# A change to a kernel

A Trainium2 kernel in raw Bass. Each change is traced through the code before it is run; then its result is given, and at the end why.

## The inputs

From the reference program:

~~~python
kernel_name = 'mk_xattn_ffn_d2_seqx_r4_d37f6e'
~~~

The reference program's inputs, by name, type and shape:

~~~text
x: float32 [8, 512, 256]
ctx_1024: float32 [8, 512, 256]
L0_xattn_ig_kernel: float32 [768, 4]
L0_xattn_ig_bias: float32 [4]
L0_xattn_fg_kernel: float32 [768, 4]
L0_xattn_fg_bias: float32 [4]
L0_xattn_outnorm_weight: float32 [4, 64]
L0_ffn_w1: float32 [256, 1024]
L0_ffn_b1: float32 [1024]
L0_ffn_w2: float32 [1024, 256]
L0_ffn_b2: float32 [256]
L1_xattn_W_Query: float32 [256, 1024]
L1_xattn_W_Key: float32 [256, 1024]
L1_xattn_W_Value: float32 [256, 1024]
L1_xattn_W_Output: float32 [1024, 256]
L1_xattn_B_Query: float32 [1024]
L1_xattn_B_Key: float32 [1024]
L1_xattn_B_Value: float32 [1024]
L1_xattn_B_Output: float32 [256]
L1_ffn_gate_w: float32 [8, 256]
L1_ffn_w1: float32 [8, 256, 256]
L1_ffn_w2: float32 [8, 256, 256]
~~~

## The kernel

This version passes the check below. Parts that the changes do not touch are left out, as marked.

~~~python
from contextlib import ExitStack
import concourse.bass as bass
from concourse import mybir
F32 = mybir.dt.float32
BF16 = mybir.dt.bfloat16
I32 = mybir.dt.int32
U32 = mybir.dt.uint32
ALU = mybir.AluOpType
ACT = mybir.ActivationFunctionType
AX = mybir.AxisListType
ds = bass.ds
P = 128
B, S, D = 8, 512, 256
N = B * S
TPB = S // P
NT = N // P
DC = D // P
MH, MD = 4, 64
F = 1024
FC = F // P
AH, AD = 16, 64
HP = AH // 2
# ... lines 23 to 30 left out
def sems(ctx, nc, phase, names):
    return {n: ctx.enter_context(nc.semaphore(f"{phase}_{n}")) for n in names.split()}
def wait_apart(eng, sem, value):
    eng.wait_ge(sem, value)
    eng.nop(nofuse=True)
def norm_batch_dve(dve, s, i, x_all, tmp, wait_free):
    for t in range(TPB):
        ins = dve.bn_stats(tmp["stats"][:, t, :], x_all[:, ds(i * TPB + t, 1), :].rearrange("p a d -> p (a d)"))
# ... lines 39 to 41 left out
        ins = dve.bn_aggr(tmp["mv"][:, t, :], tmp["stats"][:, t, :])
    ins.then_inc(s["mv"], 1)
    dve.wait_ge(s["mv"], i + 1)
    dve.tensor_scalar(tmp["ve"][:, :], tmp["mv"][:, :, 1], LN_EPS, None, ALU.add).then_inc(s["ve"], 1)
# ... lines 46 to 48 left out
        ins = dve.tensor_scalar(tmp["xn"][:, t, :], x_all[:, ds(i * TPB + t, 1), :].rearrange("p a d -> p (a d)"),
                                tmp["mv"][:, t, 0:1], tmp["rstd"][:, t:t + 1], ALU.subtract, ALU.mult)
# ... lines 51 to 57 left out
def allocator(ctx, nc, phase):
    def sb(name, shape, dt):
        return ctx.enter_context(nc.sbuf_tensor(f"{phase}_{name}", shape, dt))
    return sb
def setup(nc, c, x, x_all):
    with ExitStack() as ctx:
        s = sems(ctx, nc, "st", "x zero fill")
        with nc.Block() as block:
            @block.sync
            def _(sp):
                xv = x.rearrange("b (t p) d -> p (b t) d", p=P)
                for i in range(B):
                    sp.dma_start(x_all[:, i * TPB:(i + 1) * TPB, :], xv[:, i * TPB:(i + 1) * TPB, :]).then_inc(s["x"], 16)
                sp.wait_ge(s["x"], 16 * B)
# ... lines 72 to 96 left out
def mlstm(nc, c, x_all, ctxT_all, ctx_in, ig_kernel, ig_bias, fg_kernel, fg_bias, outnorm):
    OFF = [0, 512, 896, 1152]
    LEN = [S - P * t for t in range(TPB)]
    PACK = sum(LEN)
    GW = 36
    with ExitStack() as ctx:
        sb = allocator(ctx, nc, "ml")
        tmp = norm_tmp(sb)
        ctx_s = sb("ctx", [P, TPB, D], F32)
        qT = sb("qT", [P, DC, S], F32)
        kT = sb("kT", [P, DC, S], F32)
# ... lines 108 to 130 left out
        ps = ctx.enter_context(nc.psum_tensor("ml_ps", [P, 8, 512], F32))
        C_BANK, M_BANK, H_BANK, ROW_BANK, TURN_BANK = 0, 3, 4, 5, 6
        s = sems(ctx, nc, "ml", "w wset gw ctx vaug stats mv ve rstd xn xn_turned ctx_turned qT kT ctxT gates rows "
                 "act_rows cols_ps cols m_ps d_in d_exp d_masked c_ps c pv hT h_turned hs fin fin_pow")
        ident = c["ident"]
# ... lines 136 to 138 left out
        with nc.Block() as block:
            @block.sync
            def _(sp):
# ... lines 142 to 148 left out
                sp.dma_start(w_row[:, :], row.broadcast_to([P, D])).then_inc(s["w"], 16)
                with sp.Fori(1, B) as i:
                    sp.wait_ge(s["ctx_turned"], i)
                    sp.wait_ge(s["vaug"], i)
                    sp.dma_start(ctx_s[:, :, :], cv[ds(i, 1)].rearrange("a p t d -> p (a t) d")).then_inc(s["ctx"], 16)
            @block.gpsimd
            def _(pool):
                pool.memset(gbias[:, :], 0.0).then_inc(s["wset"], 1)
                pool.memset(vaug[:, :, :, MD:MD + 1], 1.0)
                with pool.Fori(0, B) as i:
                    norm_batch_pool(pool, s, i, tmp, c["minus_half"])
                    wait_apart(pool, s["ctx"], 16 * i + 16)
                    wait_apart(pool, s["pv"], MH * i + 1)
                    pool.tensor_copy(vaug[:, :, :, 0:MD],
                                     ctx_s[:, :, :].rearrange("p t (h d) -> p t h d", h=MH)).then_inc(s["vaug"], 1)
                    wait_apart(pool, s["kT"], i + 1)
                    pool.tensor_copy(ctxT_all[:, :, ds(i * S, S)], kT[:, :, :]).then_inc(s["ctxT"], 1)
# ... lines 166 to 175 left out
            def _(pe):
                def gate_maps(i):
                    pe.wait_ge(s["cols"], i + 1)
                    pe.wait_ge(s["qT"], i + 1)
                    pe.wait_ge(s["kT"], i + 1)
# ... lines 181 to 188 left out
                def scores(i, h):
                    pe.wait_ge(s["c"], MH * i + h + 1)
                    lo = MD * (h % 2)
                    for t in range(TPB):
                        bank, at = (t, 0) if t < 3 else (2, LEN[2])
# ... lines 194 to 196 left out
                def values(i, h):
                    pe.wait_ge(s["c"], MH * i + h + 2)
                    pe.wait_ge(s["hT"], MH * i + h + 1)
                    for t in range(TPB):
                        ins = pe.matmul(ps[0:MD + 1, H_BANK, P * t:S], vaug[:, t, h, :], C[:, OFF[t]:OFF[t] + LEN[t]],
                                        start=t == 0, stop=t == TPB - 1, skip_group_check=True)
                    ins.then_inc(s["pv"], 1)
# ... lines 204 to 249 left out
            def _(act):
                with act.Fori(0, B) as i:
# ... lines 252 to 255 left out
                    ins.then_inc(s["qT"], 1)
# ... lines 257 to 260 left out
                    ins.then_inc(s["kT"], 1)
                    act.wait_ge(s["rows"], 8 * i + 3)
                    act.activation(efg[:, :], absf[:, :], ACT.Exp, scale=-1.0).then_inc(s["act_rows"], 1)
                    act.wait_ge(s["act_rows"], 3 * i + 1)
                    act.activation(lfg[:, :], efg[:, :], ACT.Ln, bias=1.0).then_inc(s["act_rows"], 1)
                    act.wait_ge(s["rows"], 8 * i + 8)
                    act.wait_ge(s["cols_ps"], i + 1)
                    act.activation(floor[:, :], logmax[:, :], ACT.Exp, scale=-1.0).then_inc(s["act_rows"], 1)
                    for h in range(MH + 1):
                        if h < MH:
                            act.wait_ge(s["d_in"], MH * i + h + 2)
                            act.activation(Dm[:, h % 2, :], Dm[:, h % 2, :], ACT.Exp, scale=-1.0).then_inc(s["d_exp"], 1)
                        if h:
                            act.wait_ge(s["pv"], MH * i + h + 1)
                            act.wait_ge(s["h_turned"], MH * i + h)
                            act.copy(hT[:, :], ps[0:MD + 1, H_BANK, :]).then_inc(s["hT"], 1)
            @block.vector
            def _(dve):
# ... lines 279 to 283 left out
                for half in range(2):
                    src = gk_in[:, :, MH * half:MH * half + MH]
                    dst = gate_w[:, :, 32 * half:32 * half + MH]
                    dve.tensor_copy(dst[:, 0:DC, :], src[:, 0:DC, :]).then_inc(s["gw"], 1)
                    dve.tensor_tensor(dst[:, DC:2 * DC, :], src[:, DC:2 * DC, :], src[:, 2 * DC:3 * DC, :],
                                      ALU.add).then_inc(s["gw"], 1)
# ... lines 290 to 297 left out
                def weigh(i, h):
                    dve.wait_ge(s["c_ps"], MH * i + h + 2)
                    dve.wait_ge(s["d_masked"], TPB * (MH * i + h + 1))
                    dve.wait_ge(s["pv"], MH * i + h + 1)
                    for bank in range(3):
                        lo, n = OFF[bank], (LEN[bank] if bank < 2 else LEN[2] + LEN[3])
# ... lines 304 to 311 left out
                with dve.Fori(0, B) as i:
                    norm_batch_dve(dve, s, i, x_all, tmp, lambda: dve.wait_ge(s["xn_turned"], i + 1))
# ... lines 314 to 349 left out
                    fin(dve.scalar_tensor_tensor(out=nrm[:, 0, :], in0=total, scalar=-1.0, in1=total, op0=ALU.mult,
                                                 op1=ALU.max), 1)
                    fin(dve.tensor_tensor(n0, n0, cols[:, 1, :, :].rearrange("p t h -> p h t"), ALU.max), 2)
                    fin(dve.tensor_scalar(nrm[:, 1, :], nrm[:, 0, :], MIX_EPS, None, ALU.add), 3)
                    fin(dve.reciprocal(nrm[:, 2, :], nrm[:, 1, :]), 4)
                    fin(dve.tensor_tensor(hw[:, :, :], hv, wide(2), ALU.mult), 5)
                    fin(dve.tensor_reduce(nrm[:, 3, :], hw[:, :, :], AX.X, ALU.add), 6)
                    fin(dve.tensor_scalar(nrm[:, 4, :], nrm[:, 3, :], 1.0 / MD, None, ALU.mult), 7)
                    fin(dve.tensor_tensor(hw[:, :, :], hw[:, :, :], wide(4), ALU.subtract), 8)
                    fin(dve.tensor_tensor(sq[:, :, :], hw[:, :, :], hw[:, :, :], ALU.mult), 9)
                    fin(dve.tensor_reduce(nrm[:, 5, :], sq[:, :, :], AX.X, ALU.add), 10)
                    fin(dve.tensor_scalar(nrm[:, 6, :], nrm[:, 5, :], 1.0 / MD, MIX_EPS, ALU.mult, ALU.add), 11)
                    dve.wait_ge(s["fin_pow"], i + 1)
                    fin(dve.tensor_tensor(hw[:, :, :], hw[:, :, :], wide(7), ALU.mult), 12)
                    for h in range(MH):
                        ins = dve.tensor_tensor(
                            hw[:, h * TPB:(h + 1) * TPB, :], hw[:, h * TPB:(h + 1) * TPB, :],
                            w_row[:, MD * h:MD * h + MD].rearrange("p (a d) -> p a d", a=1).broadcast_to([P, TPB, MD]),
                            ALU.mult)
                    fin(ins, 13)
                    for h in range(MH):
                        xv = x_all[:, ds(i * TPB, TPB), MD * h:MD * h + MD]
                        ins = dve.tensor_tensor(xv, xv, hw[:, h * TPB:(h + 1) * TPB, :], ALU.add)
                    fin(ins, 14)
def norm_and_turn(nc, c, phase, x_all, xnT_all, rows=None):
    with ExitStack() as ctx:
        sb = allocator(ctx, nc, phase)
        tmp = norm_tmp(sb)
        ps = ctx.enter_context(nc.psum_tensor(f"{phase}_ps", [P, DC, 512], F32))
        s = sems(ctx, nc, phase, "stats mv ve rstd xn turned out stored")
        FREE_AT_START = "turned stored out".split()
        with nc.Block() as block:
            @block.gpsimd
            def _(pool):
                with pool.Fori(0, B) as i:
                    norm_batch_pool(pool, s, i, tmp, c["minus_half"])
            @block.vector
            def _(dve):
                for name in FREE_AT_START:
                    dve.sem_inc(s[name], 1)
                with dve.Fori(0, B) as i:
                    def wait_free():
                        dve.wait_ge(s["turned"], i + 1)
                        if rows is not None:
                            dve.wait_ge(s["stored"], 16 * i + 1)
                    norm_batch_dve(dve, s, i, x_all, tmp, wait_free)
            @block.tensor
            def _(pe):
                with pe.Fori(0, B) as i:
                    pe.wait_ge(s["xn"], i + 1)
                    pe.wait_ge(s["out"], i + 1)
                    for k in range(DC):
                        for t in range(TPB):
                            ins = pe.transpose(ps[:, k, P * t:P * t + P], tmp["xn"][:, t, P * k:P * k + P],
                                               c["ident"][:, :])
                    ins.then_inc(s["turned"], 1)
            @block.scalar
            def _(act):
                with act.Fori(0, B) as i:
                    act.wait_ge(s["turned"], i + 2)
                    for k in range(DC):
                        ins = act.copy(xnT_all[:, k, ds(i * S, S)], ps[:, k, :])
                    ins.then_inc(s["out"], 1)
            if rows is not None:
                @block.sync
                def _(sp):
                    rv = rows.rearrange("(b t p) d -> b p t d", p=P, t=TPB)
                    with sp.Fori(0, B) as i:
                        sp.wait_ge(s["xn"], i + 1)
                        sp.dma_start(rv[ds(i, 1), :, :, 0:D].rearrange("a p t d -> p (a t) d"),
                                     tmp["xn"][:, :, :]).then_inc(s["stored"], 16)
                    sp.wait_ge(s["stored"], 16 * B + 1)
def mlp(nc, c, x_all, xnT_all, w1, b1, w2, b2):
    with ExitStack() as ctx:
        sb = allocator(ctx, nc, "mlp")
        w1_s = sb("w1", [P, DC, F], F32)
        w2_s = sb("w2", [P, FC, D], F32)
        b1_s = sb("b1", [P, FC], F32)
        b2_s = sb("b2", [P, D], F32)
        hT = sb("hT", [P, FC, S], F32)
        ps = ctx.enter_context(nc.psum_tensor("mlp_ps", [P, 8, 512], F32))
        s = sems(ctx, nc, "mlp", "w h_ps hT y_ps y b")
        FREE_AT_START = "y y_ps".split()
        with nc.Block() as block:
            @block.sync
            def _(sp):
                sp.dma_start(w1_s[:, :, :], w1.rearrange("(c p) f -> p c f", p=P)).then_inc(s["w"], 16)
                sp.dma_start(w2_s[:, :, :], w2.rearrange("(c p) d -> p c d", p=P)).then_inc(s["w"], 16)
                sp.dma_start(b1_s[:, :], b1.rearrange("(c p) -> p c", p=P), allow_slow_non_contiguous=True).then_inc(s["w"], 16)
                sp.dma_start(b2_s[:, :], b2.rearrange("(a d) -> a d", a=1).broadcast_to([P, D])).then_inc(s["w"], 16)
            @block.tensor
            def _(pe):
                pe.wait_ge(s["w"], 64)
                with pe.Fori(0, B) as i:
                    for f in range(FC):
                        if f >= 4:
                            pe.wait_ge(s["hT"], FC * i + f - 3)
                        for k in range(DC):
                            ins = pe.matmul(ps[:, f % 4, :], w1_s[:, k, P * f:P * f + P], xnT_all[:, k, ds(i * S, S)],
                                            start=k == 0, stop=k == DC - 1)
                        ins.then_inc(s["h_ps"], 1)
                    pe.wait_ge(s["y"], TPB * i + 1)
                    pe.wait_ge(s["hT"], FC * i + FC)
                    for t in range(TPB):
                        for f in range(FC):
                            ins = pe.matmul(ps[:, 4 + t, 0:D], hT[:, f, P * t:P * t + P], w2_s[:, f, :],
                                            start=f == 0, stop=f == FC - 1)
                        ins.then_inc(s["y_ps"], 1)
            @block.scalar
            def _(act):
                act.wait_ge(s["w"], 64)
                with act.Fori(0, B) as i:
                    act.wait_ge(s["y_ps"], TPB * i + 1)
                    for f in range(FC):
                        act.wait_ge(s["h_ps"], FC * i + f + 1)
                        act.activation(hT[:, f, :], ps[:, f % 4, :], ACT.Gelu, bias=b1_s[:, f:f + 1]).then_inc(s["hT"], 1)
            @block.vector
            def _(dve):
                for name in FREE_AT_START:
                    dve.sem_inc(s[name], 1)
                dve.wait_ge(s["w"], 64)
                with dve.Fori(0, B) as i:
                    for t in range(TPB):
                        dve.wait_ge(s["y_ps"], TPB * i + t + 2)
                        xv = x_all[:, ds(i * TPB + t, 1), :].rearrange("p a d -> p (a d)")
                        dve.tensor_tensor(xv, ps[:, 4 + t, 0:D], xv, ALU.add).then_inc(s["y"], 1)
                    dve.wait_ge(s["y"], TPB * i + TPB + 1)
                    for t in range(TPB):
                        xv = x_all[:, ds(i * TPB + t, 1), :].rearrange("p a d -> p (a d)")
                        ins = dve.tensor_tensor(xv, xv, b2_s[:, :], ALU.add)
                    ins.then_inc(s["b"], 1)
# ... lines 481 to 630 stand in the diff
                                           ALU.mult, ALU.mult).then_inc(s["pn"], 1)
                every_unit(pool, body)
# ... lines 633 to 687 stand in the diff
def router(nc, c, xnT_all, gate_w, rows, prob, final, idx_get, idx_put, valid):
    with ExitStack() as ctx:
        sb = allocator(ctx, nc, "ro")
        gw = sb("gw", [E, D], F32)
        gT = sb("gT", [P, DC, E], F32)
        lT = sb("lT", [E, S], F32)
        lg = sb("lg", [P, NT, E], F32)
        red = sb("red", [P, 3, NT], F32)
        pair_a = sb("pair_a", [P, NT, E, E], F32)
        pair_b = sb("pair_b", [P, NT, E, E], F32)
        before = sb("before", [P, NT, E], F32)
        rank = sb("rank", [P, NT, E], F32)
        sel = sb("sel", [P, NT, E], F32)
        key = sb("key", [P, NT, E], F32)
        t1 = sb("t1", [P, NT, E], F32)
        t2 = sb("t2", [P, NT, E], F32)
        cnt = sb("cnt", [P, E], F32)
        cnt_b = sb("cnt_b", [P, E], BF16)
        T = sb("T", [P, E], F32)
        cand = sb("cand", [P, E], F32)
        step = sb("step", [P, E], F32)
        mask_b = sb("mask_b", [P, NT, E], BF16)
        tot = sb("tot", [P, E, NT], F32)
        offs = sb("offs", [P, E, NT + 1], F32)
        pos = sb("pos", [P, NT, E], F32)
        need = sb("need", [P, E], F32)
        chunk = sb("chunk", [P, NT, E], F32)
        slot = sb("slot", [P, NT, E], F32)
        is_chunk = sb("is_chunk", [P, NT, CT], F32)
        onehot = sb("onehot", [P, 2, NT, P], BF16)
        rhs = sb("rhs", [P, 2, NT, 3, CT], BF16)
# ... lines 719 to 721 left out
        ps = ctx.enter_context(nc.psum_tensor("ro_ps", [P, 4, 512], F32))
        s = sems(ctx, nc, "ro", "gw gT_ps gT l_ps lT lt_ps lg v ones_mm pre_mm prob exp slot_ps built")
# ... lines 724 to 732 left out
        with nc.Block() as block:
            @block.sync
            def _(sp):
                sp.dma_start(gw[:, :], gate_w).then_inc(s["gw"], 16)
                sp.wait_ge(s["prob"], 1)
                with nc.allow_non_contiguous_dma("8 probabilities per row"):
                    sp.dma_start(rows.rearrange("(t p) d -> p t d", p=P)[:, :, D:ROW], prob[:, :, :]).then_inc(s["gw"], 16)
                sp.wait_ge(s["gw"], 32)
            @block.scalar
            def _(act):
                act.wait_ge(s["v"], 2)
                act.activation(flat(lg), flat(lg), ACT.Exp).then_inc(s["exp"], 1)
            @block.tensor
            def _(pe):
                pe.wait_ge(s["gw"], 16)
                for k in range(DC):
                    ins = pe.transpose(ps[:, 0, E * k:E * k + E], gw[:, P * k:P * k + P], c["ident"][0:E, 0:E])
                ins.then_inc(s["gT_ps"], 1)
                pe.wait_ge(s["gT"], 1)
                with pe.Fori(0, B) as i:
                    pe.wait_ge(s["lT"], i + 1)
                    for k in range(DC):
                        ins = pe.matmul(ps[0:E, 1, :], gT[:, k, :], xnT_all[:, k, ds(i * S, S)], start=k == 0,
# ... lines 756 to 759 left out
                    for t in range(TPB):
                        ins = pe.transpose(ps[:, 2, t * E:t * E + E], lT[:, P * t:P * t + P],
                                           c["ident"][0:E, 0:E])
# ... lines 763 to 779 left out
            def _(dve):
# ... lines 781 to 789 left out
                with dve.Fori(0, B) as i:
# ... lines 791 to 793 left out
                    dve.tensor_copy(lg[:, ds(i * TPB, TPB), :],
                                    ps[:, 2, 0:TPB * E].rearrange("p (t e) -> p t e", e=E)).then_inc(s["lg"], 1)
                dve.wait_ge(s["lg"], B + 1)
                v(dve.tensor_reduce(red[:, 0, :], lg[:, :, :], AX.X, ALU.max))
                v(dve.tensor_tensor(lg[:, :, :], lg[:, :, :], over_e(red[:, 0, :]), ALU.subtract))
                dve.wait_ge(s["exp"], 1)
                v(dve.tensor_reduce(red[:, 1, :], lg[:, :, :], AX.X, ALU.add))
                v(dve.reciprocal(red[:, 2, :], red[:, 1, :]))
                dve.tensor_tensor(prob[:, :, :], lg[:, :, :], over_e(red[:, 2, :]), ALU.mult).then_inc(s["prob"], 1)
# ... lines 803 to 807 left out
                v(dve.tensor_tensor(pair_a[:, :, :, :], pair_a[:, :, :, :], tie, ALU.mult))
                v(dve.tensor_tensor(pair_b[:, :, :, :], pj, pe_, ALU.is_gt))
                v(dve.tensor_tensor(pair_a[:, :, :, :], pair_a[:, :, :, :], pair_b[:, :, :, :], ALU.add))
                v(dve.tensor_reduce(rank[:, :, :], pair_a[:, :, :, :], AX.X, ALU.add))
                v(dve.tensor_tensor(pair_a[:, :, :, :], pair_a[:, :, :, :], pj, ALU.mult))
                v(dve.tensor_reduce(before[:, :, :], pair_a[:, :, :, :], AX.X, ALU.add))
                v(dve.tensor_scalar(flat(sel), flat(before), 0.9, None, ALU.is_lt))
                v(dve.tensor_scalar(flat(rank), flat(rank), 1.0, None, ALU.add))
                v(dve.tensor_tensor(key[:, :, :], rank[:, :, :], prob[:, :, :], ALU.subtract))
                v(dve.tensor_tensor(key[:, :, :], key[:, :, :], sel[:, :, :], ALU.mult))
                v(dve.tensor_scalar(flat(t1), flat(sel), -FAR, FAR, ALU.mult, ALU.add))
                v(dve.tensor_tensor(key[:, :, :], key[:, :, :], t1[:, :, :], ALU.add))
                v(dve.memset(T[:, :], 0.0))
                def count(which):
                    v(dve.tensor_tensor(t2[:, :, :], key[:, :, :], over_t(which), ALU.is_lt))
                    v(dve.tensor_reduce(cnt[:, :], t2[:, :, :].rearrange("p t e -> p e t"), AX.X, ALU.add))
                    dve.tensor_copy(cnt_b[:, :], cnt[:, :]).then_inc(s["built"], 1)
                for k, bit in enumerate(STEPS):
                    v(dve.tensor_scalar(cand[:, :], T[:, :], 2.0 ** bit, None, ALU.add))
                    count(cand[:, :])
                    dve.wait_ge(s["ones_mm"], k + 1)
                    v(dve.tensor_scalar(step[:, :], ps[:, 0, 0:E], float(CAP), 2.0 ** bit, ALU.is_lt, ALU.mult))
                    v(dve.tensor_tensor(T[:, :], T[:, :], step[:, :], ALU.add))
                count(T[:, :])
                dve.wait_ge(s["ones_mm"], len(STEPS) + 1)
                v(dve.tensor_scalar(need[:, :], ps[:, 0, 0:E], -1.0, float(CAP), ALU.mult, ALU.add))
                def ranks(k):
                    dve.wait_ge(s["pre_mm"], k + 1)
                    v(dve.tensor_copy(tot[:, :, :], ps[:, 3, 0:NE].rearrange("p (t e) -> p e t", e=E)))
                    for e in range(E):
                        ins = dve.tensor_tensor_scan(offs[:, e, 1:NT + 1], c["ones_row"][:, 0:NT], tot[:, e, :], 0.0,
                                                     ALU.mult, ALU.add)
# ... lines 840 to 872 left out
                    v(dve.tensor_scalar(rhs[:, e % 2, :, 1, :], is_chunk[:, :, :], c["part"][:, 0:1], None, ALU.mult))
# ... lines 874 to 889 left out
def experts(nc, c, rows, ysum, w1, w2, idx_get, idx_put, valid):
    with ExitStack() as ctx:
        sb = allocator(ctx, nc, "ex")
# ... lines 893 to 903 left out
        ps = ctx.enter_context(nc.psum_tensor("ex_ps", [P, 8, 512], F32))
        s = sems(ctx, nc, "ex", "w ix got w_ps wT x_ps xT sc sv h_ps hT y_ps y put landed")
        EC = EF // P
        FREE_AT_START = "w_ps landed y_ps".split()
        with nc.Block() as block:
            @block.sync
            def _(sp):
                with sp.Fori(0, E) as e:
                    sp.wait_ge(s["w_ps"], 2 * e + 1)
                    sp.dma_start(w1_in[:, :, :], w1[ds(e, 1)].rearrange("a (c p) d -> p (a c) d", p=P)).then_inc(s["w"], 16)
                    sp.dma_start(w2_in[:, :, :], w2[ds(e, 1)].rearrange("a (c p) f -> p (a c) f", p=P)).then_inc(s["w"], 16)
            @block.gpsimd
            def _(pool):
                with pool.Fori(0, E) as e:
# ... lines 918 to 923 left out
                    for t in range(CT):
                        pool.indirect_dma_start(
                            out=ysum, out_offset=bass.IndirectOffsetOnAxis(ap=ix[:, 1, t:t + 1], axis=0),
                            in_=y[:, t, :], in_offset=None, compute_op=ALU.add).then_inc(s["put"], 16)
# ... lines 928 to 930 left out
            def _(pe):
                with pe.Fori(0, E) as e:
# ... lines 933 to 960 left out
                    ins.then_inc(s["y_ps"], 1)
            @block.scalar
            def _(act):
                with act.Fori(0, E) as e:
                    act.wait_ge(s["y_ps"], e + 1)
# ... lines 966 to 973 left out
            def _(dve):
                for name in FREE_AT_START:
                    dve.sem_inc(s[name], 1)
                with dve.Fori(0, E) as e:
# ... lines 978 to 980 left out
                    dve.tensor_copy(vl[:, :], valid[:, ds(e, 1), :].rearrange("p a t -> p (a t)")).then_inc(s["ix"], 1)
# ... lines 982 to 987 left out
                    dve.tensor_tensor(sc[:, :], xg[:, :, ds(e + D, 1)].rearrange("p t a -> p (t a)"), vl[:, :],
                                      ALU.mult).then_inc(s["sc"], 1)
                    dve.wait_ge(s["sc"], e + 1)
                    dve.wait_ge(s["y_ps"], e + 2)
# ... lines 992 to 995 left out
def clear_sum(nc, ysum):
    with ExitStack() as ctx:
        z = ctx.enter_context(nc.sbuf_tensor("cl_z", [P, D], F32))
        s = sems(ctx, nc, "cl", "z out")
# ... lines 1000 to 1011 left out
def finish(nc, x_all, ysum, out):
    with ExitStack() as ctx:
        y = ctx.enter_context(nc.sbuf_tensor("fi_y", [P, 2, TPB, D], F32))
        s = sems(ctx, nc, "fi", "y0 y1 sum out")
        yv = ysum[0:N, :].rearrange("(t p) d -> p t d", p=P)
        ov = out.rearrange("b (t p) d -> p (b t) d", p=P)
        with nc.Block() as block:
            @block.sync
            def _(sp):
                for i in range(B):
                    if i >= 2:
                        sp.wait_ge(s["sum"], i - 1)
                    sp.dma_start(y[:, i % 2, :, :], yv[:, i * TPB:(i + 1) * TPB, :]).then_inc(s[f"y{i % 2}"], 16)
            @block.vector
            def _(dve):
                for i in range(B):
                    dve.wait_ge(s[f"y{i % 2}"], 16 * (i // 2 + 1))
                    xv = x_all[:, i * TPB:(i + 1) * TPB, :]
                    dve.tensor_tensor(xv, xv, y[:, i % 2, :, :], ALU.add).then_inc(s["sum"], 1)
            @block.scalar
            def _(act):
                for i in range(B):
                    act.wait_ge(s["sum"], i + 1)
                    act.dma_start(ov[:, i * TPB:(i + 1) * TPB, :], x_all[:, i * TPB:(i + 1) * TPB, :]).then_inc(s["out"], 16)
                act.wait_ge(s["out"], 16 * B)
def build(nc, a, rows, ysum, out):
    with ExitStack() as ctx:
        sb = allocator(ctx, nc, "k")
        x_all = sb("x", [P, NT, D], F32)
        c = {"ident": sb("ident", [P, P], F32), "sel": sb("sel", [MH, MH, P], F32), "lower": sb("lower", [P, P], F32),
             "lower_bf": sb("lower_bf", [P, P], BF16), "ones_row": sb("ones_row", [P, S], F32),
             "ones_bf": sb("ones_bf", [P, P], BF16), "minus_half": sb("minus_half", [P, 16], F32),
             "earlier": sb("earlier", [P, E, E], F32), "slot": sb("slot", [P, P], F32), "part": sb("part", [P, 1], F32),
             "tile_no": sb("tile_no", [P, NT], F32), "spare": sb("spare", [P, 1], F32)}
# ... lines 1046 to 1094 left out
~~~

## The check

Each version is built for the chip and then run in the instruction-level simulator with its race detector on. The run must end, and the outputs must be finite and agree with the reference within bounds. A version can fail by a data race, a semaphore race, a deadlock, NaN or inf, wrong values, a read of memory that it has not written, or a refusal by the build. The simulator fills memory that was never written with NaN and refuses most reads of bytes that still belong to an earlier tile.

## Change 1, to the kernel above

~~~diff
--- before.py
+++ after.py
@@ -481,150 +481,218 @@
 def attention(nc, c, x_all, xnT_all, ctxT_all, Wq, Wk, Wv, Wo, Bq, Bk, Bv, Bo):
     U = HP * B
     NBL = 2 * TPB
+    F32R = mybir.dt.float32r
     with ExitStack() as ctx:
         sb = allocator(ctx, nc, "at")
+        w_next = sb("w_next", [P, 3, DC, P], F32)
+        b_next = sb("b_next", [P, 3], F32)
         w_s = sb("w", [P, 3, DC, P], F32)
         b_s = sb("b", [P, 3], F32)
-        wo_s = sb("wo", [P, D], F32)
+        wo_s = sb("wo", [P, HP, D], F32)
         bo_s = sb("bo", [P, D], F32)
-        qT = sb("qT", [P, 2, S], F32)
-        kT = sb("kT", [P, 2, S], F32)
+        q2 = sb("q2", [P, 2, 2, S], F32R)
+        k_own = sb("k_own", [P, 2, S], F32R)
+        k2 = sb("k2", [P, 2, 2, 2, S], F32R)
         vT = sb("vT", [P, S], F32)
         V = sb("V", [P, 2, TPB, P], F32)
         Pr = sb("Pr", [P, 4, S], F32)
-        PT = sb("PT", [P, 2, TPB, S], F32)
+        PT = sb("PT", [P, 2, 2, TPB, S], F32)
         oT = sb("oT", [P, S], F32)
         nmax = sb("nmax", [P, 4], F32)
         rsum = sb("rsum", [P, 4], F32)
         rinv = sb("rinv", [P, 4], F32)
         ps = ctx.enter_context(nc.psum_tensor("at_ps", [P, 8, 512], F32))
-        S_BANK, T_BANK, A_BANK, O_BANK, Y_BANK = 0, 3, 5, 6, 7
-        s = sems(ctx, nc, "at", "w wo bo q_ps qT k_ps kT v_ps vT vturned V s_ps nmax exp rinv pn t_ps pt pv oT y_ps x bo_add")
+        S_BANK, T_BANK, A_BANK, O_BANK, Y_BANK = 0, 2, 4, 6, 7
+        s = sems(ctx, nc, "at", "w wo bo scaled q_ps qh ql k_ps kh kl k2 v_ps vT vturned V s_ps nmax exp rinv pn t_ps "
+                 "pt_v pt_a pv oT y_ps x bo_add")
         w_dram = [W.rearrange("(c p) n -> p c n", p=P) for W in (Wq, Wk, Wv)]
         b_dram = [b.rearrange("(a p) -> p a", p=P) for b in (Bq, Bk, Bv)]
-        wo_dram = Wo.rearrange("(a p) d -> a p d", p=P)
+        wo_dram = Wo.rearrange("(a p) d -> p a d", p=P)
         LOADS = 6
+        ON_ACT = (4, 5)
+        BY_ACT = [sum(j in ON_ACT for j in range(n)) for n in range(NBL + 1)]
+        BY_DVE = [n - BY_ACT[n] for n in range(NBL + 1)]
         def every_unit(eng, body):
             body(0, 0, first=True)
-            with eng.Fori(0, (U - 2) // 2) as pair:
-                body(pair * 2 + 1, 1)
-                body(pair * 2 + 2, 0)
+            with eng.Fori(0, HP - 1) as hp:
+                with eng.Fori(0, B // 2 - 1) as pair:
+                    body(hp * B + pair * 2 + 1, 1)
+                    body(hp * B + pair * 2 + 2, 0)
+                body(hp * B + (B - 1), 1, switch=hp)
+                body(hp * B + B, 0)
+            with eng.Fori(0, B // 2 - 1) as pair:
+                body(pair * 2 + (U - B + 1), 1)
+                body(pair * 2 + (U - B + 2), 0)
             body(U - 1, 1, last=True)
+            body(U, 0, drain=True)
+        def wait_turned_copies(eng, u, n):
+            eng.wait_ge(s["pt_v"], u * BY_DVE[NBL] + BY_DVE[n])
+            if BY_ACT[n]:
+                eng.wait_ge(s["pt_a"], u * BY_ACT[NBL] + BY_ACT[n])
         with nc.Block() as block:
             @block.sync
             def _(sp):
                 def load_qkv(hp):
                     for k in range(3):
-                        sp.dma_start(w_s[:, k, :, :], w_dram[k][:, :, ds(hp * P, P)]).then_inc(s["w"], 16)
-                        sp.dma_start(b_s[:, k:k + 1], b_dram[k][:, ds(hp, 1)], allow_slow_non_contiguous=True).then_inc(s["w"], 16)
-                def load_o(hp):
-                    sp.dma_start(wo_s[:, :], wo_dram[ds(hp, 1)].rearrange("a p d -> (a p) d")).then_inc(s["wo"], 16)
+                        sp.dma_start(w_next[:, k, :, :], w_dram[k][:, :, ds(hp * P, P)]).then_inc(s["w"], 16)
+                        sp.dma_start(b_next[:, k:k + 1], b_dram[k][:, ds(hp, 1)], allow_slow_non_contiguous=True
+                                     ).then_inc(s["w"], 16)
+                def double_keys(u, par):
+                    sp.wait_ge(s["kh"], u + 1)
+                    sp.wait_ge(s["kl"], u + 1)
+                    for h in range(2):
+                        for half in range(2):
+                            sp.dma_start(k2[AD * half:AD * half + AD, par, h, :, :],
+                                         k_own[AD * h:AD * h + AD, :, :]).then_inc(s["k2"], 16)
                 load_qkv(0)
-                load_o(0)
+                sp.dma_start(wo_s[:, :, :], wo_dram).then_inc(s["wo"], 16)
                 sp.dma_start(bo_s[:, :], Bo.rearrange("(a d) -> a d", a=1).broadcast_to([P, D])).then_inc(s["bo"], 16)
-                with sp.Fori(1, HP) as hp:
-                    sp.wait_ge(s["vT"], hp * B)
-                    sp.wait_ge(s["kT"], hp * B)
-                    sp.wait_ge(s["qT"], hp * B)
-                    load_qkv(hp)
-                    sp.wait_ge(s["y_ps"], hp * B)
-                    load_o(hp)
+                sp.wait_ge(s["scaled"], 1)
+                load_qkv(1)
+                double_keys(0, 0)
+                def body(u, par, first=False, last=False, switch=None, drain=False):
+                    if drain or last:
+                        return
+                    double_keys(u + 1, 1 - par)
+                    if switch is not None:
+                        sp.wait_ge(s["scaled"], switch + 2)
+                        load_qkv(switch + 2 - (switch + 2) // HP)
+                every_unit(sp, body)
+                sp.wait_ge(s["w"], 16 * LOADS * (HP + 1))
             @block.tensor
             def _(pe):
                 def project(u, k):
                     src = xnT_all if k == 0 else ctxT_all
                     b = u % B
                     if k == 0:
-                        pe.wait_ge(s["w"], 16 * LOADS * (u // B + 1))
+                        pe.wait_ge(s["scaled"], u // B + 1)
+                        pe.wait_ge(s["vT"], u)
+                    elif k == 1:
                         pe.wait_ge(s["V"], u)
                     else:
-                        pe.wait_ge(s["qT" if k == 1 else "kT"], u + 1)
+                        pe.wait_ge(s["ql"], u + 1)
                     for d in range(DC):
-                        ins = pe.matmul(ps[:, A_BANK, :], w_s[:, k, d, :], src[:, d, ds(b * S, S)],
+                        ins = pe.matmul(ps[:, A_BANK + k % 2, :], w_s[:, k, d, :], src[:, d, ds(b * S, S)],
                                         start=d == 0, stop=d == DC - 1)
                     ins.then_inc(s[("q_ps", "k_ps", "v_ps")[k]], 1)
                 def turn_values(u):
                     pe.wait_ge(s["vT"], u + 1)
+                    pe.wait_ge(s["kl"], u + 1)
                     for t in range(TPB):
-                        ins = pe.transpose(ps[:, A_BANK, P * t:P * t + P], vT[:, P * t:P * t + P], c["ident"][:, :])
+                        ins = pe.transpose(ps[:, A_BANK + 1, P * t:P * t + P], vT[:, P * t:P * t + P], c["ident"][:, :])
                     ins.then_inc(s["vturned"], 1)
-                def score(u, par, j):
-                    if j >= 3:
-                        pe.wait_ge(s["exp"], NBL * u + j - 2)
+                def score(u, par, j, first):
+                    if j >= 2 or not first:
+                        pe.wait_ge(s["exp"], NBL * u + j - 1)
                     if j == 0:
-                        pe.wait_ge(s["qT"], u + 1)
-                        pe.wait_ge(s["kT"], u + 1)
-                    lo, q = AD * (j // TPB), P * (j % TPB)
-                    pe.matmul(ps[:, S_BANK + j % 3, :], qT[lo:lo + AD, par, q:q + P], kT[lo:lo + AD, par, :],
-                              start=True, stop=True).then_inc(s["s_ps"], 1)
-                def turn(u, j):
+                        pe.wait_ge(s["ql"], u + 1)
+                        pe.wait_ge(s["k2"], 64 * (u + 1))
+                    h, q = j // TPB, P * (j % TPB)
+                    for part in range(2):
+                        ins = pe.matmul(ps[:, S_BANK + j % 2, :], q2[:, par, h, q:q + P], k2[:, par, h, part, :],
+                                        start=part == 0, stop=part == 1)
+                    ins.then_inc(s["s_ps"], 1)
+                def turn(u, j, first=False):
                     pe.wait_ge(s["pn"], NBL * u + j + 1)
                     if j >= 2:
-                        pe.wait_ge(s["pt"], NBL * u + j - 1)
+                        wait_turned_copies(pe, u, j - 1)
+                    elif not first:
+                        wait_turned_copies(pe, u - 1, NBL - 1 + j)
                     for t in range(TPB):
                         ins = pe.transpose(ps[:, T_BANK + j % 2, P * t:P * t + P], Pr[:, j % 4, P * t:P * t + P],
                                            c["ident"][:, :])
                     ins.then_inc(s["t_ps"], 1)
-                def body(u, par, first=False, last=False):
-                    for j in range(NBL):
-                        score(u, par, j)
-                        if j >= 2:
-                            turn(u, j - 2)
-                    for k in range(2):
-                        if not last:
-                            project(u + 1, k)
-                        turn(u, NBL - 2 + k)
-                    if not last:
-                        project(u + 1, 2)
-                    pe.wait_ge(s["pt"], NBL * u + NBL)
-                    pe.wait_ge(s["V"], u + 1)
-                    pe.wait_ge(s["x"], u)
-                    for t in range(TPB):
+                def weigh_values(u, par, part):
+                    if part == 0:
+                        wait_turned_copies(pe, u, NBL)
+                        pe.wait_ge(s["V"], u + 1)
+                    for t in (2 * part, 2 * part + 1):
                         for h in range(2):
                             ins = pe.matmul(ps[AD * h:AD * h + AD, O_BANK, :], V[:, par, t, AD * h:AD * h + AD],
-                                            PT[:, h, t, :], start=t == 0, stop=t == TPB - 1)
-                    ins.then_inc(s["pv"], 1)
-                    if not last:
-                        turn_values(u + 1)
-                    pe.wait_ge(s["oT"], u + 1)
-                    pe.wait_ge(s["wo"], 16 * (u // B + 1))
-                    for t in range(TPB):
-                        ins = pe.matmul(ps[:, Y_BANK - t // 2, D * (t % 2):D * (t % 2) + D], oT[:, P * t:P * t + P],
-                                        wo_s[:, :], start=True, stop=True)
+                                            PT[:, par, h, t, :], start=t == 0, stop=t == TPB - 1)
+                    if part == 1:
+                        ins.then_inc(s["pv"], 1)
+                def output(u, half):
+                    if half == 0:
+                        pe.wait_ge(s["oT"], u + 1)
+                        pe.wait_ge(s["wo"], 16)
+                    for t in (2 * half, 2 * half + 1):
+                        ins = pe.matmul(ps[:, Y_BANK - half, D * (t % 2):D * (t % 2) + D], oT[:, P * t:P * t + P],
+                                        wo_s[:, ds(u // B, 1), :].rearrange("p a d -> p (a d)"), start=True, stop=True)
                     ins.then_inc(s["y_ps"], 1)
+                def body(u, par, first=False, last=False, switch=None, drain=False):
+                    for j in range(NBL):
+                        if not drain:
+                            score(u, par, j, first)
+                        if j >= 2 and not drain:
+                            turn(u, j - 2, first)
+                        if j < 2 and not first:
+                            turn(u - 1, NBL - 2 + j)
+                        if j < 3 and not last and not drain:
+                            project(u + 1, j)
+                        if j in (3, 4) and not first:
+                            weigh_values(u - 1, 1 - par, j - 3)
+                        if j == 5 and not last and not drain:
+                            turn_values(u + 1)
+                        if j in (6, 7) and not first:
+                            output(u - 1, j - 6)
                 for k in range(3):
                     project(0, k)
                 turn_values(0)
                 every_unit(pe, body)
             @block.scalar
             def _(act):
-                def evacuate(u, par, k):
-                    act.wait_ge(s["k_ps" if k == 1 else "v_ps"], u + 1)
-                    if k == 2:
-                        act.wait_ge(s["vturned"], u)
-                    dst = kT[:, par, :] if k == 1 else vT[:, :]
-                    act.activation(dst, ps[:, A_BANK, :], ACT.Identity, bias=b_s[:, k:k + 1]
-                                   ).then_inc(s["kT" if k == 1 else "vT"], 1)
-                def body(u, par, first=False, last=False):
+                def queries(u, par):
+                    act.wait_ge(s["q_ps"], u + 1)
+                    for h in range(2):
+                        own = slice(AD * h, AD * h + AD)
+                        ins = act.activation(q2[own, par, h, :], ps[own, A_BANK, :], ACT.Identity, bias=b_s[own, 0:1])
+                    ins.then_inc(s["qh"], 1)
+                def keys(u):
+                    act.wait_ge(s["k_ps"], u + 1)
+                    if not (isinstance(u, int) and u == 0):
+                        act.wait_ge(s["k2"], 64 * u)
+                    act.activation(k_own[:, 0, :], ps[:, A_BANK + 1, :], ACT.Identity, bias=b_s[:, 1:2]
+                                   ).then_inc(s["kh"], 1)
+                def values(u):
+                    act.wait_ge(s["v_ps"], u + 1)
+                    act.wait_ge(s["vturned"], u)
+                    act.activation(vT[:, :], ps[:, A_BANK, :], ACT.Identity, bias=b_s[:, 2:3]).then_inc(s["vT"], 1)
+                def body(u, par, first=False, last=False, switch=None, drain=False):
+                    ahead = not last and not drain
                     for j in range(NBL):
-                        act.wait_ge(s["nmax"], NBL * u + j + 1)
-                        if not first or j > 3:
-                            act.wait_ge(s["t_ps"], NBL * u + j - 3)
-                        act.activation(Pr[:, j % 4, :], ps[:, S_BANK + j % 3, :], ACT.Exp, bias=nmax[:, j % 4:j % 4 + 1],
-                                       accum_out=rsum[:, j % 4:j % 4 + 1]).then_inc(s["exp"], 1)
-                    if not last:
-                        evacuate(u + 1, 1 - par, 1)
-                        evacuate(u + 1, 1 - par, 2)
-                    act.wait_ge(s["pv"], u + 1)
-                    act.wait_ge(s["y_ps"], u)
-                    act.copy(oT[:, :], ps[:, O_BANK, :]).then_inc(s["oT"], 1)
-                act.wait_ge(s["w"], 16 * LOADS)
-                evacuate(0, 0, 1)
-                evacuate(0, 0, 2)
+                        if not drain:
+                            act.wait_ge(s["nmax"], NBL * u + j + 1)
+                            if not first or j > 3:
+                                act.wait_ge(s["t_ps"], NBL * u + j - 3)
+                            act.activation(Pr[:, j % 4, :], ps[:, S_BANK + j % 2, :], ACT.Exp,
+                                           bias=nmax[:, j % 4:j % 4 + 1], accum_out=rsum[:, j % 4:j % 4 + 1]
+                                           ).then_inc(s["exp"], 1)
+                        if j == 0 and ahead:
+                            queries(u + 1, 1 - par)
+                        if j == 1 and ahead:
+                            keys(u + 1)
+                        if j == 2 and ahead:
+                            values(u + 1)
+                        if j == 5 and not first:
+                            act.wait_ge(s["pv"], u)
+                            act.copy(oT[:, :], ps[:, O_BANK, :]).then_inc(s["oT"], 1)
+                        if not drain and j - 2 in ON_ACT:
+                            act.wait_ge(s["t_ps"], NBL * u + j - 1)
+                            q = P * ((j - 2) % TPB)
+                            act.copy(PT[:, par, (j - 2) // TPB, :, q:q + P],
+                                     ps[:, T_BANK + j % 2, :].rearrange("p (t q) -> p t q", t=TPB)
+                                     ).then_inc(s["pt_a"], 1)
+                act.wait_ge(s["scaled"], 1)
+                queries(0, 0)
+                keys(0)
+                values(0)
                 every_unit(act, body)
             @block.gpsimd
             def _(pool):
-                def body(u, par, first=False, last=False):
+                def body(u, par, first=False, last=False, switch=None, drain=False):
+                    if drain:
+                        return
                     for j in range(NBL):
                         wait_apart(pool, s["rinv"], NBL * u + j + 1)
                         pool.tensor_scalar(Pr[:, j % 4, :], Pr[:, j % 4, :], rinv[:, j % 4:j % 4 + 1], 1.0,
@@ -633,55 +701,79 @@
             @block.vector
             def _(dve):
                 def queries(u, par):
-                    dve.wait_ge(s["q_ps"], u + 1)
-                    dve.tensor_scalar(qT[:, par, :], ps[:, A_BANK, :], b_s[:, 0:1], AD ** -0.5, ALU.add, ALU.mult
-                                      ).then_inc(s["qT"], 1)
+                    dve.wait_ge(s["qh"], u + 1)
+                    for h in range(2):
+                        own, other = slice(AD * h, AD * h + AD), slice(AD - AD * h, 2 * AD - AD * h)
+                        ins = dve.scalar_tensor_tensor(out=q2[other, par, h, :], in0=ps[own, A_BANK, :],
+                                                       scalar=b_s[own, 0:1], in1=q2[own, par, h, :], op0=ALU.add,
+                                                       op1=ALU.subtract)
+                    ins.then_inc(s["ql"], 1)
+                def keys(u):
+                    dve.wait_ge(s["kh"], u + 1)
+                    dve.scalar_tensor_tensor(out=k_own[:, 1, :], in0=ps[:, A_BANK + 1, :], scalar=b_s[:, 1:2],
+                                             in1=k_own[:, 0, :], op0=ALU.add, op1=ALU.subtract).then_inc(s["kl"], 1)
                 def values(u, par):
                     dve.wait_ge(s["vturned"], u + 1)
-                    dve.tensor_copy(V[:, par, :, :], ps[:, A_BANK, :].rearrange("p (t d) -> p t d", t=TPB)
+                    dve.tensor_copy(V[:, par, :, :], ps[:, A_BANK + 1, :].rearrange("p (t d) -> p t d", t=TPB)
                                     ).then_inc(s["V"], 1)
                 def row_max(u, j):
                     dve.wait_ge(s["s_ps"], NBL * u + j + 1)
-                    dve.tensor_reduce(nmax[:, j % 4:j % 4 + 1], ps[:, S_BANK + j % 3, :], AX.X, ALU.max, negate=True
+                    dve.tensor_reduce(nmax[:, j % 4:j % 4 + 1], ps[:, S_BANK + j % 2, :], AX.X, ALU.max, negate=True
                                       ).then_inc(s["nmax"], 1)
                 def row_sum(u, j):
                     dve.wait_ge(s["exp"], NBL * u + j + 1)
                     dve.reciprocal(rinv[:, j % 4:j % 4 + 1], rsum[:, j % 4:j % 4 + 1]).then_inc(s["rinv"], 1)
-                def keep(u, j):
+                def keep(u, par, j):
+                    if j in ON_ACT:
+                        return
                     dve.wait_ge(s["t_ps"], NBL * u + j + 1)
                     q = P * (j % TPB)
-                    dve.tensor_copy(PT[:, j // TPB, :, q:q + P],
-                                    ps[:, T_BANK + j % 2, :].rearrange("p (t q) -> p t q", t=TPB)).then_inc(s["pt"], 1)
-                def add_out(u):
-                    dve.wait_ge(s["y_ps"], u + 1)
-                    for half in range(2):
-                        xv = x_all[:, ds((u % B) * TPB + 2 * half, 2), :].rearrange("p t d -> p (t d)")
-                        ins = dve.tensor_tensor(xv, ps[:, Y_BANK - half, :], xv, ALU.add)
-                    ins.then_inc(s["x"], 1)
-                def body(u, par, first=False, last=False):
+                    dve.tensor_copy(PT[:, par, j // TPB, :, q:q + P],
+                                    ps[:, T_BANK + j % 2, :].rearrange("p (t q) -> p t q", t=TPB)).then_inc(s["pt_v"], 1)
+                def add_out(u, half):
+                    dve.wait_ge(s["y_ps"], 2 * u + half + 1)
+                    xv = x_all[:, ds((u % B) * TPB + 2 * half, 2), :].rearrange("p t d -> p (t d)")
+                    dve.tensor_tensor(xv, ps[:, Y_BANK - half, :], xv, ALU.add).then_inc(s["x"], 1)
+                def switch_weights(hp):
+                    dve.wait_ge(s["w"], 16 * LOADS * (hp + 1))
+                    dve.tensor_scalar(b_s[:, 0:1], b_next[:, 0:1], AD ** -0.5, None, ALU.mult)
+                    dve.tensor_copy(b_s[:, 1:3], b_next[:, 1:3])
+                    dve.tensor_scalar(w_s[:, 0, :, :], w_next[:, 0, :, :], AD ** -0.5, None, ALU.mult)
+                    dve.tensor_copy(w_s[:, 1:3, :, :], w_next[:, 1:3, :, :]).then_inc(s["scaled"], 1)
+                def body(u, par, first=False, last=False, switch=None, drain=False):
+                    ahead = not last and not drain
+                    if switch is not None:
+                        dve.wait_ge(s["vT"], u + 1)
+                        switch_weights(switch + 1)
                     for j in range(NBL):
-                        row_max(u, j)
-                        if j == 0 and not first:
-                            add_out(u - 1)
-                        if j >= 1:
-                            row_sum(u, j - 1)
-                        if j >= 3:
-                            keep(u, j - 3)
-                    row_sum(u, NBL - 1)
-                    keep(u, NBL - 3)
-                    if not last:
-                        queries(u + 1, 1 - par)
-                    keep(u, NBL - 2)
-                    keep(u, NBL - 1)
-                    if not last:
-                        values(u + 1, 1 - par)
-                dve.wait_ge(s["w"], 16 * LOADS)
+                        if not drain:
+                            row_max(u, j)
+                            if j >= 1:
+                                row_sum(u, j - 1)
+                        if j >= 2 and not drain:
+                            keep(u, par, j - 2)
+                        if j < 2 and not first:
+                            keep(u - 1, 1 - par, NBL - 2 + j)
+                        if j == 1 and ahead:
+                            queries(u + 1, 1 - par)
+                        if j == 2 and ahead:
+                            keys(u + 1)
+                        if j == 6 and ahead:
+                            values(u + 1, 1 - par)
+                        if j == 7:
+                            if not drain:
+                                row_sum(u, j)
+                            if not first:
+                                add_out(u - 1, 0)
+                                add_out(u - 1, 1)
+                switch_weights(0)
                 dve.wait_ge(s["bo"], 16)
+                dve.wait_ge(s["scaled"], 1)
                 queries(0, 0)
+                keys(0)
                 values(0, 0)
                 every_unit(dve, body)
-                add_out(U - 1)
-                dve.wait_ge(s["x"], U)
+                dve.wait_ge(s["x"], 2 * U)
                 with dve.Fori(0, NT) as t:
                     xv = x_all[:, ds(t, 1), :].rearrange("p a d -> p (a d)")
                     dve.tensor_tensor(xv, xv, bo_s[:, :], ALU.add).then_inc(s["bo_add"], 1)
~~~

### Trace

1. The diff, hunk by hunk.
 - Declarations: new `w_next`, `b_next`; `wo_s` holds all HP slices; `qT`/`kT` become `q2`, `k_own`, `k2`, of dtype `F32R`; `PT` gains a parity dimension. Banks move to S 0-1, T 2-3, A 4-5, O 6, Y 7 (and 6). New semaphores are `scaled qh ql kh kl k2 pt_v pt_a`.
 - `every_unit`: nested `Fori`, a `switch` body and a `drain` body.
 - sync: loads go to `w_next`, and `double_keys` copies `k_own` into `k2` by DMA.
 - tensor: work for unit u-1 is spread through body u, and scores take two K=128 matmuls.
 - scalar: `queries`, `keys`, `values`, and the PT copies for j in (4, 5).
 - gpsimd: returns early on drain.
 - vector: residuals `ql`, `kl`, `switch_weights`, and `add_out` in halves.

2. Space. Attention per partition: 3072 + 12 + 3072 + 12 + 8192 + 1024 + 8192 (`q2`) + 4096 (`k_own`) + 16384 (`k2`) + 2048 + 4096 + 8192 + 32768 (`PT`) + 2048 + 48 = 93256 bytes. `x_all` is 32768. `xnT_all` and `ctxT_all`, at DC × N fp32 by their indexing, are 32768 each, and the printed constants are under 8 KiB. That is near 199000 of about 212992. Some allocations are in left-out lines, so the full total cannot be formed; no overflow is shown.

3. Unit order. U = 64, B = 8. `body(0, 0)` comes first. For hp=0 the inner pairs give 1..6, then 7 with switch=0, then 8. For hp=6 they give 49..54, 55 with switch=6, then 56. The tail gives 57..62, then 63 (last) and 64 (drain). Parity alternates, and every unit appears once.

4. Weight loads. `load_qkv(0)` and `load_qkv(1)` are followed by seven switches with index `switch + 2 - (switch + 2) // HP`. Switch 0 gives 2, switch 5 gives 7, and switch 6 gives 8 - 1 = 7, a harmless repeat. Nine loads match the final wait of 16*6*9. Each `w_next` refill waits `scaled >= switch + 2`, and the last instruction of `switch_weights(switch + 1)` raises that count. The refill therefore follows the reads.

5. Can `w_s`/`b_s` change under a reader? At u=7, DVE waits `vT >= 8`. Reaching that needs ACT `values(7)`, after its queries and keys for 7, and PE's last projection of unit 7. PE then waits `scaled >= 2` before projecting unit 8, and DVE's own reads of `b_s` for unit 7 are covered by its wait for `vturned >= 8`, which follows PE's wait for `kl >= 8`, so neither buffer is overwritten early.

6. Arithmetic of the scores. For h=0, `q2[0:64]` holds the high part and `q2[64:128]` the residual; for h=1 the halves swap. `k2` should hold the same keys in both partition halves, part 0 high and part 1 residual. The two matmuls sum (qh+ql)(kh+kl). The `AD ** -0.5` factor is in the query weights and bias. The intended formula is correct.

7. Operands of the residual writes. `scalar_tensor_tensor` for queries reads one PSUM tensor, `ps[own, A_BANK, :]`, and one SBUF tensor, `q2[own, ...]`, with the pointer scalar on the same partitions. At most one PSUM tensor input is respected, and there is no pair of SBUF tensor inputs in different quadrants. The output on the other half starts at partition 64 or 0. Nothing here is illegal under the VectorE page.

8. Operands of the DMA that doubles keys:
 `sp.dma_start(k2[AD * half:AD * half + AD, par, h, :, :], k_own[AD * h:AD * h + AD, :, :]).then_inc(s["k2"], 16)`.
 Both shapes are [64, 2, 512], so shape is no problem. Both tensors were declared with `F32R = mybir.dt.float32r`, so the dtypes look equal and the copy looks plain. Is it plain to the DMA path? The Trainium skill's "DMA: Bandwidth & Descriptors" says a float32r source is read as float32, so a transfer whose destination is float32r always counts as a cast. It limits casts to SWDGE, issued from GpSimd, and says the limit is enforced at build time.

9. Which engine issues it? `double_keys` is called with `sp` inside `@block.sync`. The same page makes SP an HWDGE issuer, and HWDGE may not cast. The call carries no bitcast to `F32` on either side: `k2` and `k_own` are sliced directly. The first instance is `double_keys(0, 0)`, emitted unconditionally before `every_unit(sp, body)`. Building meets it before anything runs. This is a refusal.

10. Remaining places: the `k2` counts. Four DMAs of 16 per unit give 64 per unit. PE waits 64*(u+1), and ACT waits 64*u before rewriting `k_own`. Unit u+1's DMAs follow `kh`, which follows that wait, so no two units share the count in flight. The full-count rule holds.

11. A banks. Project k=0 writes bank 4 after `vT >= u`, the last read by `values` of the earlier unit. k=1 writes bank 5 after `V >= u`. k=2 writes bank 4 after `ql`, which itself follows `qh`. `turn_values` writes bank 5 after `kl`, and `kl` follows `kh`. Every reader is covered.

12. Bank 6 is shared by O and by `Y_BANK - 1`. `output(u-1, 1)` overwrites it after `oT` shows the ACT copy done. The next `weigh_values(u)` in body u+1 waits for `pt_v` through `keep(u, 7)`. That DVE instruction comes after `add_out(u-1, 1)` at j=7 of body u, on a queue the PSUM page calls strict FIFO, so the removed `x` wait is replaced by this count. `oT` itself is rewritten only after `pv` of the next unit, issued after the output matmuls that read it.

13. PT counts. `ON_ACT` gives BY_ACT[8] = 2 and BY_DVE[8] = 6. For turn j=6, `wait_turned_copies(u, 5)` asks 6u + 4 on `pt_v` and 2u + 1 on `pt_a`: copies 0..3 on DVE and 4 on ACT, so bank 2 is free. For j=0 of a later unit it asks for copy 6 of unit u-1 (n=7, 6(u-1) + 5). Counts agree.

14. Weighing. Steps 4, 5 and 10 to 13 find the new synchronisation consistent, and no wrong value follows from step 6. Step 9 is met on every schedule and at build time: SP's HWDGE queue is asked to write a float32r destination, which counts as a cast and needs the GpSimd queue. The forecast is a refusal by the build at the first `double_keys` DMA.

Verdict before the run: the build refuses it (chance of passing: 8 in 100).

### Result

The version was refused by the build.

~~~text
ValueError: only gpsimd can initiate dmas that cast (dtypes that differ, or float32r to float32r), but attempted to cast in_=AP(tensor=SBTensorHandle(name='at_k_own', shape=VecI64([128, 2, 512]), dtype=dt.float32r, base_partition=0, manual_sbuf_range=None, manual_base_name=None, donated_from=None), offset=0, ap=[[1024, 64], [512, 2], [1, 512]], const_val=None, runtime_checks=(), dep_tracking_offset=None) to out=AP(tensor=SBTensorHandle(name='at_k2', shape=VecI64([128, 2, 2, 2, 512]), dtype=dt.float32r, base_partition=0, manual_sbuf_range=None, manual_base_name=None, donated_from=None), offset=0, ap=[[4096, 64], [512, 2], [1, 512]], const_val=None, runtime_checks=(), dep_tracking_offset=None)
  line 1152, in build: attention(nc, c, x_all, xnT_all, ctxT_all, a["L1_xattn_W_Query"], a["L1_xattn_W_Key"],
  line 533, in attention: @block.sync
  line 552, in _: double_keys(0, 0)
  line 545, in double_keys: sp.dma_start(k2[AD * half:AD * half + AD, par, h, :, :],
~~~

## Trying a fix

Steps 8 and 9 found it: the message refuses the float32r copy from `at_k_own` to `at_k2`, shown with 64 partitions, issued by sync at `double_keys(0, 0)`. All four copies per unit, in every unit, need the gpsimd queue, with kh, kl and k2 ordering kept.

~~~diff
--- before.py
+++ after.py
@@ -538,11 +538,4 @@
                         sp.dma_start(b_next[:, k:k + 1], b_dram[k][:, ds(hp, 1)], allow_slow_non_contiguous=True
                                      ).then_inc(s["w"], 16)
-                def double_keys(u, par):
-                    sp.wait_ge(s["kh"], u + 1)
-                    sp.wait_ge(s["kl"], u + 1)
-                    for h in range(2):
-                        for half in range(2):
-                            sp.dma_start(k2[AD * half:AD * half + AD, par, h, :, :],
-                                         k_own[AD * h:AD * h + AD, :, :]).then_inc(s["k2"], 16)
                 load_qkv(0)
                 sp.dma_start(wo_s[:, :, :], wo_dram).then_inc(s["wo"], 16)
@@ -550,13 +543,7 @@
                 sp.wait_ge(s["scaled"], 1)
                 load_qkv(1)
-                double_keys(0, 0)
-                def body(u, par, first=False, last=False, switch=None, drain=False):
-                    if drain or last:
-                        return
-                    double_keys(u + 1, 1 - par)
-                    if switch is not None:
-                        sp.wait_ge(s["scaled"], switch + 2)
-                        load_qkv(switch + 2 - (switch + 2) // HP)
-                every_unit(sp, body)
+                with sp.Fori(0, HP - 1) as hp:
+                    sp.wait_ge(s["scaled"], hp + 2)
+                    load_qkv(hp + 2 - (hp + 2) // HP)
                 sp.wait_ge(s["w"], 16 * LOADS * (HP + 1))
             @block.tensor
@@ -691,8 +678,18 @@
             @block.gpsimd
             def _(pool):
+                def double_keys(u, par):
+                    wait_apart(pool, s["kh"], u + 1)
+                    wait_apart(pool, s["kl"], u + 1)
+                    for h in range(2):
+                        for half in range(2):
+                            pool.dma_start(k2[AD * half:AD * half + AD, par, h, :, :],
+                                           k_own[AD * h:AD * h + AD, :, :]).then_inc(s["k2"], 16)
+                double_keys(0, 0)
                 def body(u, par, first=False, last=False, switch=None, drain=False):
                     if drain:
                         return
                     for j in range(NBL):
+                        if j == 3 and not last:
+                            double_keys(u + 1, 1 - par)
                         wait_apart(pool, s["rinv"], NBL * u + j + 1)
                         pool.tensor_scalar(Pr[:, j % 4, :], Pr[:, j % 4, :], rinv[:, j % 4:j % 4 + 1], 1.0,
~~~

All float32r copies now leave from gpsimd, so the refusal goes. Before block 3, `kh` and `kl` for u + 1 need only ACT and DVE work from blocks 1 and 2, which need no later pool work, so no wait cycle appears. The counts stay 64 per unit on `k2` and nine loads on `w`. No space is added. A later build rule on float32r or a fault hidden in the unrun rest is the main risk. Chance of passing: 72 in 100.

The patched version was refused by the build.

~~~text
IndexError: For AP AP { tensor: Py(0x7fc863f34180), offset: Int(0), ap: BoxedI64Pairs([[1024, 128], [131072, 2], [1, 1024]]), const_val: None, runtime_checks: RuntimeChecks(None), dep_tracking_offset: None }, index DynSlice(start=RuntimeValue(val=BinaryOp(left=RuntimeValue(val=BinaryOp(left=RuntimeValue(val=BinaryOp(left=RuntimeValue(val=RegisterHandles(handles=(RegisterHandle(name="SP_SP___fori_1260_i_snap_1263", engine=SP),)), min_val=0, max_val=6, guaranteed_mod_val=0, out_of_modulus=1), right=RuntimeValue(val=2, min_val=2, max_val=2, guaranteed_mod_val=0, out_of_modulus=2), op=add), min_val=2, max_val=8, guaranteed_mod_val=0, out_of_modulus=1), right=RuntimeValue(val=BinaryOp(left=RuntimeValue(val=BinaryOp(left=RuntimeValue(val=RegisterHandles(handles=(RegisterHandle(name="SP_SP___fori_1260_i_snap_1263", engine=SP),)), min_val=0, max_val=6, guaranteed_mod_val=0, out_of_modulus=1), right=RuntimeValue(val=2, min_val=2, max_val=2, guaranteed_mod_val=0, out_of_modulus=2), op=add), min_val=2, max_val=8, guaranteed_mod_val=0, out_of_modulus=1), right=RuntimeValue(val=8, min_val=8, max_
~~~

### A second try, on top of the first

The first fault is gone: no cast is refused now. The build goes on and rejects an index that the first refusal hid. The message is cut before the bound it names, but it shows a size-8 dimension-free view, pairs `[[1024, 128], [131072, 2], [1, 1024]]`, indexed by an SP loop value of 0 to 6, plus 2, giving 2 to 8, with a second operand built from the same sum. That is `load_qkv(hp + 2 - (hp + 2) // HP)`, whose slice is `ds(hp * P, P)` on 1024 columns. Each operand's range is kept alone: 8 minus the least quotient 0 is 8, and 8 * 128 + 128 is 1152, past 1024, although the true value is 7. Change 1 wrote this expression. Only slices 2 to 7 remain to be loaded, so the loop should count them directly, without the repeat of slice 7.

~~~diff
--- before.py
+++ after.py
@@ -543,8 +543,8 @@
                 sp.wait_ge(s["scaled"], 1)
                 load_qkv(1)
-                with sp.Fori(0, HP - 1) as hp:
-                    sp.wait_ge(s["scaled"], hp + 2)
-                    load_qkv(hp + 2 - (hp + 2) // HP)
-                sp.wait_ge(s["w"], 16 * LOADS * (HP + 1))
+                with sp.Fori(2, HP) as hp:
+                    sp.wait_ge(s["scaled"], hp)
+                    load_qkv(hp)
+                sp.wait_ge(s["w"], 16 * LOADS * HP)
             @block.tensor
             def _(pe):
~~~

The index now ranges over 2 to 7, so the slice ends at 1024 at most. Load hp waits `scaled >= hp`, the count it waited before. Eight loads give 768 on `w`, which is what `switch_weights(7)` and the final wait ask. The other printed indices, `u // B` up to 7 and `u % B` up to 7, stay inside. What remains is a fault in the parts never run, such as float32r rules or space. Chance of passing: 71 in 100.

The patched version passed the check.

The run confirms that the gpsimd copies and direct load index build and pass; it was not on a chip, and no run tested the copies without the new load loop. The patch cures both faults. It takes the key copies off sync's stream, which still issues the weight loads: pool now waits for `kh` and `kl` before block 3. Float32 views on sync, which step 9 points to, are another place. "need only ACT and DVE work" is false: `k_ps` needs PE's projection. "size-8 dimension-free view" is false: the pairs show 128, 2 and 1024.

## Why change 1 failed

Equal dtypes do not always make a plain copy. The Trainium skill's "DMA: Bandwidth & Descriptors" says that a float32r source is read as float32, so a float32r destination always casts, and that casts belong to the GpSimd queue. The earlier version declared `qT` and `kT` as `F32` and copied neither by DMA, so the rule had nothing to meet.

The second rule is about run-time indices. The build bounds a difference from the range of each operand, as if the two were independent, and does not see that both come from one loop value. An index whose true values all fit can then be refused. The message is cut before it names a bound, so this is inferred from the operand ranges that it prints and from the plain index, which the build accepts. The loads were protected before the change because their index was the plain loop variable of `sp.Fori(1, HP)`.

On a chip. The build refuses this version, so no program exists and nothing reaches a chip.

The trace in hindsight. Steps 8 and 9 decided the first refusal, and both hold. Step 4 worked out the true values of the load index, 2 to 7 and then 7 again, and called the repeat harmless. At run time it would be, but the build refused the expression that makes it, a fault which the first refusal hid and the trace did not forecast. Recounted: the attention tiles add to 93256 bytes, the nine loads of change 1 match 16*6*9, four DMAs of 16 give 64 per unit, and BY_DVE[8] = 6 with BY_ACT[8] = 2. Step 2 rested partly on left-out allocations and said so. The patched version keeps the waits and counts behind steps 5 and 10 to 13, with the key copies issued from gpsimd. It makes eight loads, so the repeat and the total of nine in step 4 are not what ran.

To carry over. When a change redeclares SBUF tiles as float32r, check each DMA that writes them: a float32r destination counts as a cast even from a float32r source, so issue it from gpsimd, behind the same waits, or, for a copy between two such tiles, use float32 views on both sides. Check each run-time index as well by the range of its operands taken apart, and prefer the plain loop variable to a difference that only stays in bounds because its operands move together.
